# A change to a kernel

A Trainium2 kernel in raw Bass. Each change is traced through the code before it is run; then its result is given, and at the end why.

## The inputs

From the reference program:

~~~python
kernel_name = 'mk_xattn_seq_d4_seqx_r8_47b00c'
~~~

The reference program's inputs, by name, type and shape:

~~~text
x: float32 [16, 56, 256]
ctx_1024: float32 [16, 1500, 128]
pos_1xS: int32 [1, 56]
mask_BxS2_bk0: bool [16, 1500]
mask_BxS_ik0: int32 [16, 56]
L0_xattn_W_mem: float32 [256, 128]
L0_xattn_W_gate: float32 [256, 512]
L0_xattn_b_gate: float32 [256]
L0_xattn_norm_w: float32 [256]
L1_xattn_ln_q_g: float32 [256]
L1_xattn_ln_q_b: float32 [256]
L1_xattn_Wq: float32 [256, 1024]
L1_xattn_Wkv: float32 [128, 2048]
L1_xattn_Wo: float32 [1024, 256]
L1_xattn_attn_gate: float32 [1]
L1_xattn_ln_ff_g: float32 [256]
L1_xattn_ln_ff_b: float32 [256]
L1_xattn_W1: float32 [256, 1024]
L1_xattn_W2: float32 [1024, 256]
L1_xattn_ff_gate: float32 [1]
L2_xattn_ln_in_w: float32 [256]
L2_xattn_ln_post_attn_w: float32 [256]
L2_xattn_ln_post_cross_w: float32 [256]
L2_xattn_v_qkv: float32 [256, 768]
L2_xattn_l_qkv: float32 [256, 768]
L2_xattn_v_dense: float32 [256, 256]
L2_xattn_l_dense: float32 [256, 256]
L2_xattn_cq_w: float32 [256, 128]
L2_xattn_ckv_w: float32 [128, 256]
L2_xattn_cdense_w: float32 [128, 256]
L2_xattn_v_gate: float32 [256, 688]
L2_xattn_v_up: float32 [256, 688]
L2_xattn_v_down: float32 [688, 256]
L2_xattn_l_gate: float32 [256, 688]
L2_xattn_l_up: float32 [256, 688]
L2_xattn_l_down: float32 [688, 256]
L3_xattn_ln_q_g: float32 [256]
L3_xattn_ln_q_b: float32 [256]
L3_xattn_Wq: float32 [256, 1024]
L3_xattn_Wkv: float32 [128, 2048]
L3_xattn_Wo: float32 [1024, 256]
L3_xattn_attn_gate: float32 [1]
L3_xattn_ln_ff_g: float32 [256]
L3_xattn_ln_ff_b: float32 [256]
L3_xattn_W1: float32 [256, 1024]
L3_xattn_W2: float32 [1024, 256]
L3_xattn_ff_gate: float32 [1]
~~~

## The kernel

This version passes the check below. Parts that the changes do not touch are left out, as marked.

~~~python
import numpy as np
import concourse.bass as bass
from concourse import mybir
from concourse.alu_op_type import AluOpType as ALU
from contextlib import ExitStack
F32 = mybir.dt.float32
F32R = mybir.dt.float32r
BF16 = mybir.dt.bfloat16
U8 = mybir.dt.uint8
I32 = mybir.dt.int32
ACT = mybir.ActivationFunctionType
AX = mybir.AxisListType
B, S, D, C, KEYS = 16, 56, 256, 128, 1500
PAD = 64
TOKENS = B * S
NT = TOKENS // 128
TILES = (range(0, 4), range(4, NT))
HEADS = 16
HQ = HEADS * S
RT = HQ // 128
KP, KT = 125, 12
CH = 3
CHK = KEYS // CH
QUAD = 4 * S
PAIR = 2 * S
# ... lines 26 to 42 left out
ENGINES = 4
class Steps:
    def __init__(self, sem):
        self.sem, self.n = sem, 0
# ... lines 47 to 49 left out
class Passed:
    def __init__(self, e):
        self.e, self.most = e, {}
    def wait_ge(self, sem, value):
        if value > self.most.get(sem.name, 0):
            self.most[sem.name] = value
            self.e.wait_ge(sem, value)
class Products:
# ... lines 58 to 64 stand in the diff
        return len(self.who) - 1
def tokens(arr, k, half):
    return arr[:, k, HALF * S * half:HALF * S * (half + 1)]
# ... lines 68 to 71 left out
def build(nc, io, out):
    with ExitStack() as ctx:
        def sem(name):
            return ctx.enter_context(nc.semaphore(name))
        def sbuf(name, width, dt=F32, scope=ctx):
            return scope.enter_context(nc.sbuf_tensor(name, [128, width], dt))[:, :]
        psum = [ctx.enter_context(nc.psum_tensor(f"bank{i}", [128, 512], F32)) for i in range(8)]
        X = sbuf("x_nat", NT * D).rearrange("p (t d) -> p t d", t=NT)
# ... lines 80 to 82 left out
        QO_flat = sbuf("q_and_o", B * HQ)
# ... lines 84 to 88 left out
        ident = sbuf("ident", 128)
# ... lines 90 to 92 left out
        mean_var = sbuf("mean_var", NT * 2).rearrange("p (t s) -> p t s", t=NT)
        st = sbuf("row_stats", 8 * NT).rearrange("p (a t) -> p a t", t=NT)
# ... lines 95 to 104 left out
        A = sbuf("area", 12 * TOKENS, scope=dense)
        W = sbuf("weights", 10240, scope=dense)
        XN = sbuf("x_normed", 2 * NT * D, scope=dense).rearrange("p (k t d) -> p k t d", k=2, t=NT)
# ... lines 108 to 116 left out
        def parts(name, width):
# ... lines 118 to 139 left out
        sbuf("to_wo_b", KT * C, scope=loaded)
        wo_low_b = sbuf("wo_low_b", 2 * D, F32R, scope=loaded)
        loaded.close()
        KTs = [KT_high, [sbuf(f"keys_T_low{i}", KEYS, F32R, scope=att) for i in range(2)]]
        KNs = [KN_high, [sbuf(f"keys_nat_low{i}", KT * C, F32R, scope=att) for i in range(2)]]
        att.close()
# ... lines 146 to 152 stand in the diff
        n_rc = sbuf("n_recip", 2 * 8, scope=narrow).rearrange("p (a u) -> p a u", a=2)
        n_rcT = sbuf("n_recip_T", 2 * S, scope=narrow)
        n_own = sbuf("n_own", QUAD, scope=narrow)
        n_sum = sbuf("n_sum", S, scope=narrow)
        n_rows = sbuf("n_recip_rows", S, scope=narrow)
        CK = [sbuf(f"n_keys{i}", KEYS, scope=narrow) for i in range(2)]
# ... lines 159 to 200 left out
        ff_rows = QO_flat[:, 2048:2048 + NT * D].rearrange("p (t d) -> p t d", t=NT)
# ... lines 202 to 210 left out
        wcq, wck, wcv, wcd = w3(8960, 2, C), value_w[:, 0:C], value_w[:, C:2 * C], value_w[:, 2 * C:2 * C + D]
        wgu = W[:, 0:8 * II].rearrange("p (x n) -> p x n", x=8)
        wdown = w3(8 * II, 12, D)
        QKT = QO_flat[:, 0:4 * (TOKENS + 8)].rearrange("p (k n) -> p k n", k=4)
        VB = QO_flat[:, 4096:8192].rearrange("p (b j c) -> p b j c", b=B, j=8)
        KB = [QO_flat[:, at:at + 4 * HALF_ROWS].rearrange("p (b k n) -> p b k n", b=2, k=2)
# ... lines 217 to 222 stand in the diff
        OT = A[:, 4096:4096 + 2 * TOKENS].rearrange("p (k n) -> p k n", k=2)
        cqT = QO_flat[:, 4 * KT * QUAD:4 * KT * QUAD + B * S]
# ... lines 225 to 231 stand in the diff
        s_made, s_emptied_act, s_emptied_dve = sem("s_made"), sem("s_emptied_act"), sem("s_emptied_dve")
        prod = Products(s_made, {"act": s_emptied_act, "dve": s_emptied_dve})
        s_l0_kt = [sem(f"s_l0_keysT{i}") for i in range(4)]
# ... lines 235 to 246 left out
        s_stat, s_row, s_root, s_row_act = sem("s_stats"), sem("s_rows"), sem("s_root"), sem("s_rows_act")
# ... lines 248 to 261 left out
        s_n_pa, s_n_pd, s_n_pv = sem("s_n_p_act"), sem("s_n_p_dve"), sem("s_n_sums")
        s_n_rt, s_n_rtc, s_n_rr = sem("s_n_recip_T"), sem("s_n_recip_T_out"), sem("s_n_recip_rows")
        s_n_own, s_n_sum, s_n_out, s_n_zero = sem("s_n_own"), sem("s_n_sum"), sem("s_n_out"), sem("s_n_zero")
        s_n_rrc = sem("s_n_recip_rows_out")
        def join(e, on, n):
            e.drain().then_inc(s_join, 1)
            on.wait_ge(s_join, ENGINES * n)
        turn = [0]
        def either():
            turn[0] += 1
            return ("act", "dve")[turn[0] % 2]
        stat_steps, row_steps = Steps(s_stat), Steps(s_row)
        root_steps, row_act_steps = Steps(s_root), Steps(s_row_act)
        cut_steps, ao_high_steps = Steps(s_cut), Steps(s_ao_high)
        w_cut_steps, ff_whole_steps = Steps(s_w_cut), Steps(s_ff_whole)
# ... lines 277 to 284 stand in the diff
            def plan(self, h):
                for _ in TILES[h]:
                    self.stat.append(stat_steps.step(2 if self.kind == "layer" else 1))
                self.var.append(row_steps.step())
                self.root.append(root_steps.step())
                self.rstd.append(row_steps.step())
                self.mask.append([row_steps.step() for _ in range(2)] if self.masked else [])
# ... lines 292 to 306 stand in the diff
        mc_prod = [prod.take("dve") for _ in range(NT)]
        mcT_prod = {(k, h): prod.take("act") for k in range(2) for h in range(2)}
        gate_prod = [prod.take("dve") for _ in range(NT)]
        sq_steps, l0_var, l0_root, l0_rstd, x_ready = [], [], [], [], []
# ... lines 311 to 317 stand in the diff
                        l0_var.append(row_steps.step())
                        l0_root.append(root_steps.step())
                        l0_rstd.append(row_steps.step())
                        x_ready.extend(row_steps.step() for _ in TILES[h])
                    self.q_norm.plan(h)
                self.q_norm.turn(0)
            def plan(self):
# ... lines 325 to 327 left out
                for half in range(2):
                    for j in range(9):
# ... lines 330 to 335 left out
                        for hh in range(2):
                            if j:
                                self.absorbed[j - 1, half, hh] = prod.take(either())
                                self.order.append(("absorbed", j - 1, half, hh))
                self.value = {(j, half): prod.take("dve") for half in range(2) for j in range(8)}
                self.ao_high = {x: ao_high_steps.step() for x in self.value}
# ... lines 342 to 348 stand in the diff
                self.wo.append(prod.take("dve"))
                self.up, self.ff_whole, self.ff_cut = {}, {}, {}
                for half in range(2):
# ... lines 352 to 367 left out
        in_norm = g1.next_norm
        in_norm.turn(1)
        cross_norm = norm("rms", "L2_ln_post_cross_w", None, False)
        cq_prod = []
# ... lines 372 to 406 stand in the diff
        def dve_rows(e, on, n, h):
            ts = tiles_of(h)
            on.wait_ge(*n.stat[TILES[h][-1]])
            src, eps, scale = ((mean_var[:, ts, 1], 1e-5, 1.0) if n.kind == "layer"
                               else (st[:, 3, ts], 1e-6, 1.0 / D))
            e.tensor_scalar(st[:, 0, ts], src, scale, eps, ALU.mult, ALU.add).then_inc(s_row, 1)
            on.wait_ge(*n.root[h])
            e.reciprocal(st[:, 2, ts], st[:, 1, ts]).then_inc(s_row, 1)
            on.wait_ge(*n.rstd[h])
            if n.masked:
                on.wait_ge(s_flags, 3)
                for m in range(2):
                    e.tensor_tensor(st[:, 4 + m, ts], st[:, 2, ts], expert[:, m, ts], ALU.mult).then_inc(s_row, 1)
# ... lines 420 to 430 stand in the diff
            for (m, k), i in n.parts[h].items():
                at = 2 + k if n.kind == "layer" else 2 * m + k
                yield i, XT[:, at, 512 * h:512 * h + width], width, k
        def dve_norm_out(e, on, n, h):
            for i, dst, width, k in turned(n, h):
                on.wait_ge(*prod.made[i])
                e.tensor_scalar(dst, bank(i)[:, 0:width], vec(n.g, k), None, ALU.mult).then_inc(s_emptied_dve, 1)
        def act_root(e, on, var, h):
            ts = tiles_of(h)
            on.wait_ge(*var[h])
            e.activation(st[:, 1, ts], st[:, 0, ts], ACT.Sqrt).then_inc(s_root, 1)
        def act_masked_rows(e, on, n, h):
# ... lines 443 to 449 stand in the diff
                e.activation(dst, bank(i)[:, 0:width], ACT.Identity, scale=vec(n.g, k),
                             bias=vec(n.bias, k)).then_inc(s_emptied_act, 1)
        def cut(e, on, steps, high, low, whole):
            e.tensor_scalar(high, whole, 1.0, 1.0, ALU.mult, ALU.mult).then_inc(steps[0][0], 1)
            on.wait_ge(*steps[0])
            e.tensor_tensor(low, whole, high.bitcast(F32), ALU.subtract).then_inc(steps[1][0], 1)
        def dve_norm_cut(e, on, n, h):
            for i, whole, width, k in turned(n, h):
                on.wait_ge(*prod.emptied[i])
                cols = slice(512 * h, 512 * h + width)
                cut(e, on, n.cut[h][k], XT_r[:, k, cols], XT_r[:, 2 + k, cols], whole)
        def norm_out(on, n, h):
            for i in n.parts[h].values():
                on.wait_ge(*prod.emptied[i])
# ... lines 464 to 469 left out
        def dve_stats(e, on, n, t):
            if n.kind == "layer":
                e.bn_stats(mv[:, t, :], X[:, t, :]).then_inc(s_stat, 1)
                on.wait_ge(s_stat, n.stat[t][1] - 1)
# ... lines 474 to 480 stand in the diff
                i = products[t]
                on.wait_ge(*prod.made[i])
                if gate is None:
                    x = e.tensor_tensor(X[:, t, :], bank(i)[:, 0:D], X[:, t, :], ALU.add)
                else:
                    x = e.scalar_tensor_tensor(X[:, t, :], bank(i)[:, 0:D], gates[:, gate:gate + 1], X[:, t, :],
                                               ALU.mult, ALU.add)
                x.then_inc(s_emptied_dve, 1)
                if n:
                    on.wait_ge(*prod.emptied[i])
                    dve_stats(e, on, n, t)
        def empty(e, on, i, me, dst, src, scale):
# ... lines 493 to 495 left out
            if me == "act":
                e.activation(dst, src, ACT.Copy, scale=scale).then_inc(s_emptied_act, 1)
            else:
                e.tensor_scalar(dst, src, scale, None, ALU.mult).then_inc(s_emptied_dve, 1)
        def pe_q0(e, on):
            on.wait_ge(s_w["l0"], 48)
            for half, i in enumerate(q0_prod):
# ... lines 503 to 505 left out
                x.then_inc(s_made, 1)
# ... lines 507 to 518 left out
        def sp_l0_keysT(e, on):
            for b in range(B):
                if b >= 4:
                    on.wait_ge(s_sc, 3 * ((b - 4) // 2 + 1))
                e.dma_start(kt0[b % 4], io["ctxT"][b]).then_inc(s_l0_kt[b % 4], 16)
# ... lines 524 to 661 left out
        def dve_l0_gate(e, on):
# ... lines 663 to 665 left out
            def gate(t):
# ... lines 667 to 705 left out
        def pe_queries(e, on, g):
            norm_out(on, g.q_norm, 0)
            on.wait_ge(s_w[f"l{g.l}a"], 32)
            for kind, *at in g.order:
# ... lines 710 to 723 left out
                else:
# ... lines 725 to 727 left out
                    on.wait_ge(*prod.emptied[g.q[j, half]])
                    e.matmul(bank(i)[:, 0:HALF * S], g_wkT[64 * hh:64 * hh + 64, j, :],
                             qT[64 * hh:64 * hh + 64, j, HALF * S * half:HALF * S * (half + 1)],
                             start=True, stop=True).then_inc(s_made, 1)
# ... lines 732 to 746 left out
        def pool_wq(e, on, g):
            on.wait_ge(s_w[f"l{g.l}q"], 16)
            for k in range(2):
                cut(e, on, g.wq_cut[k], wq_high[g.l][k], wq_low[:, k, :], g_wq[:, k, :])
        class Cross:
            def __init__(self, n):
                self.n = n
                self.u0, self.g0, self.b0 = n * U, n * G, n * B
# ... lines 755 to 804 left out
        def sp_wo(e, on, x, l):
# ... lines 806 to 808 left out
            e.dma_start(wo_a.rearrange("p (k n) -> p k n", k=6), wo[:, 0:6, :]).then_inc(s_w[f"l{l}o"], 16)
            e.dma_start(wo_b.rearrange("p (k n) -> p k n", k=2), wo[:, 6:8, :]).then_inc(s_w[f"l{l}o"], 16)
        def sp_cross(e, on, x, first):
            def keysT(b):
                if b >= 2:
                    on.wait_ge(*x.scores((b - 1) * RT - 1, 2))
                e.dma_start(kt_raw[b % 2], io["ctxT"][b]).then_inc(s_ktl[b % 2], 16)
# ... lines 816 to 820 left out
            def mask(b):
                if b:
                    on.wait_ge(*x.mask(b - 1))
                e.dma_start(mask_raw, io["mask"][b:b + 1, :].to_broadcast([128, KEYS])).then_inc(s_ml, 16)
# ... lines 825 to 827 left out
            else:
                mask(1)
                for b in range(2, B):
# ... lines 831 to 837 stand in the diff
                g, b = group_of(u), u // RT
                lo = column(u)
# ... lines 840 to 896 left out
        def act_cross(e, on, x):
            for s in range(U + 1):
                u = s - 1
                if u >= 0:
# ... lines 901 to 904 left out
                    for c in range(CH):
                        on.wait_ge(*x.transposed(u, c))
                        e.copy(PTs[0][g % 2][0:KP, 4 * c:4 * c + 4, lo:lo + 128],
                               psum[3 + c][0:KP, :].rearrange("p (k r) -> p k r", k=4)).then_inc(s_eh, 1)
                    if units_of(g)[-1] == u:
# ... lines 910 to 913 left out
                        e.copy(inverse[g % 2][:, 0:n], psum[6 + g % 2][:, 0:n]).then_inc(s_in, 1)
# ... lines 915 to 918 left out
        def dve_cross(e, on, x):
            def maxima(u):
# ... lines 921 to 933 left out
                e.tensor_reduce(mx[:, u % 4, 3:4], mx[:, u % 4, 0:3], AX.X, ALU.max, negate=True).then_inc(s_nx, 1)
            def o_out(g):
# ... lines 936 to 940 left out
                e.tensor_tensor(QO[:, b, lo:lo + n], acc[:, 0:n], inverse[g % 2][:, 0:n], ALU.mult).then_inc(s_ov, 1)
# ... lines 942 to 1021 left out
        def pe_gated(e, on, g, after):
# ... lines 1023 to 1035 left out
            def onto_tokens(t, i, low, w):
                bank_free(on, i)
                at = slice(128 * t, 128 * t + 128)
# ... lines 1039 to 1073 left out
        def act_gated(e, on, g, after):
# ... lines 1075 to 1080 left out
            for (j, half), i in g.up.items():
# ... lines 1082 to 1089 left out
                e.activation(tokens(ao_high, j, half), bank(i)[:, 0:HALF * S], ACT.Gelu).then_inc(s_emptied_act, 1)
            if after:
                join(e, on, after)
        def dve_gated(e, on, g, after):
# ... lines 1094 to 1106 left out
            for (j, half), i in g.up.items():
# ... lines 1108 to 1110 left out
                on.wait_ge(*prod.emptied[i])
# ... lines 1112 to 1126 left out
        def pool_gated(e, on, g, after):
            on.wait_ge(s_w[f"l{g.l}u"], 16)
            for k in range(2):
                cut(e, on, g.w1_cut[k], w1_r[0][:, k, :], w1_r[1][:, k, :], g_w1[:, k, :])
            on.wait_ge(s_w[f"l{g.l}d"], 16)
# ... lines 1132 to 1137 left out
        def sp_experts(e, on):
            e.dma_start(types, io["types"]).then_inc(s_types, 16)
            e.dma_start(pos[0:S, :], io["pos"].to_broadcast([S, S])).then_inc(s_types, 16)
            e.dma_start(table[0:S, :], io["rope"]).then_inc(s_types, 16)
            e.dma_start(tidx[0:S, :], io["index"]).then_inc(s_types, 16)
            e.dma_start(head16, io["head16"]).then_inc(s_types, 16)
            e.dma_start(head4, io["head4"]).then_inc(s_types, 16)
            e.dma_start(pick[0:8], io["pick"]).then_inc(s_types, 16)
            e.dma_start(causal, io["causal"]).then_inc(s_types, 16)
            on.wait_ge(*prod.made[g1.up[7, 1]])
            for m, n in enumerate("vl"):
                e.dma_start(wqkv[:, 2 * m:2 * m + 2, :],
                            io[f"L2_{n}_qkv"].rearrange("(k p) n -> p k n", p=128)).then_inc(s_w["l2q"], 16)
                e.dma_start(wden[:, 2 * m:2 * m + 2, :],
                            io[f"L2_{n}_dense"].rearrange("(k p) n -> p k n", p=128)).then_inc(s_w["l2q"], 16)
        def sp_l2a(e, on):
            on.wait_ge(*prod.made[g1.down[NT - 1]])
            w = s_w["l2a"]
            e.dma_start(wcq, io["L2_cq_w"].rearrange("(k p) n -> p k n", p=128)).then_inc(w, 16)
            e.dma_start(value_w[:, 0:2 * C], io["L2_ckv_w"]).then_inc(w, 16)
            e.dma_start(wcd, io["L2_cdense_w"]).then_inc(w, 16)
        def dve_flags(e, on):
            on.wait_ge(s_types, 128)
            e.tensor_scalar(st[:, 6:8, :], types, 1.0, None, ALU.is_equal).then_inc(s_flags, 1)
            on.wait_ge(s_flags, 1)
            e.tensor_tensor(expert[:, 0, :], st[:, 6, :], st[:, 7, :], ALU.mult).then_inc(s_flags, 1)
            on.wait_ge(s_flags, 2)
            e.tensor_scalar(expert[:, 1, :], expert[:, 0, :], -1.0, 1.0, ALU.mult, ALU.add).then_inc(s_flags, 1)
# ... lines 1166 to 1174 left out
        def pe_rope(e, on, i):
# ... lines 1176 to 1181 left out
            x.then_inc(s_made, 1)
        def pool_background(e, on, g):
            e.memset(QO_flat[:, 4096:8192], 0.0).then_inc(s_back, 1)
            for x in SS_flat:
                e.memset(x, 0.0).then_inc(s_back, 1)
# ... lines 1187 to 1193 stand in the diff
            on.wait_ge(s_w["l2q"], 64)
            def queries_keys(t):
                on.wait_ge(s_rot, 3 * t)
                if t == TILES[1][0]:
                    norm_out(on, in_norm, 1)
# ... lines 1199 to 1202 left out
            def values(p):
                on.wait_ge(s_sco, p - 2)
                on.wait_ge(s_val_out, 4 * p)
                for b in range(2):
                    at = PAIR * p + S * b
# ... lines 1208 to 1213 left out
            def turn(t):
                on.wait_ge(s_rot_sum, t + 1)
                on.wait_ge(s_turned_out, t)
                for k in range(4):
                    x = e.transpose(front_bank(F_TURN)[:, 128 * k:128 * k + 128],
                                    rotA[t % 2][:, 128 * k:128 * k + 128], ident)
                x.then_inc(s_turned, 1)
            def scores(p):
                if p == 0:
                    on.wait_ge(*prod.emptied[g1.down[NT - 1]])
# ... lines 1224 to 1228 left out
                for k in range(2):
                    for b in range(2):
                        at = PAIR * p + S * b
# ... lines 1232 to 1241 left out
            def sums(p):
# ... lines 1243 to 1245 left out
                for b in range(2):
                    for j in range(8):
                        at = 64 * (2 * (j // 4) + b)
# ... lines 1249 to 1283 left out
            on.wait_ge(s_w["l2a"], 48)
# ... lines 1285 to 1287 left out
            for half, i in enumerate(cq_prod):
# ... lines 1289 to 1295 left out
                x.then_inc(s_made, 1)
# ... lines 1297 to 1336 left out
        def dve_front(e, on):
# ... lines 1338 to 1341 left out
            def rotate(t):
                on.wait_ge(s_qk, t + 1)
                on.wait_ge(s_turned, t - 1)
                e.tensor_tensor(rotA[t % 2].rearrange("p (h c) -> p h c", c=HD2), qk, turn_table(t, 0, HD2),
                                ALU.mult).then_inc(s_rot, 1)
                for d in range(2):
                    e.tensor_tensor(
# ... lines 1349 to 1351 left out
                        ALU.mult).then_inc(s_rot, 1)
            def shift(t):
# ... lines 1354 to 1363 left out
                e.tensor_reduce(self_st[:, t % 2, 0, :], rows, AX.X, ALU.max).then_inc(s_s1, 1)
                on.wait_ge(s_s1, 4 * t + 3)
                e.tensor_tensor(rows, rows, self_spread(self_st[:, t % 2, 0, :]), ALU.subtract).then_inc(s_s1, 1)
            def normalise(t):
                rows = SS[t % 2][:, :, 0:S]
                on.wait_ge(s_se, t + 1)
                e.tensor_reduce(self_st[:, t % 2, 1, :], rows, AX.X, ALU.add).then_inc(s_s2, 1)
# ... lines 1371 to 1373 left out
                e.tensor_tensor(rows, rows, self_spread(self_st[:, t % 2, 2, :]), ALU.mult).then_inc(s_s2, 1)
            def residual(t):
                on.wait_ge(s_den, t + 1)
                for m in range(2):
                    on.wait_ge(s_res, 2 * t + m)
                    e.scalar_tensor_tensor(X[:, t, :], front_bank(F_DENSE)[:, D * m:D * m + D], expert[:, m, t:t + 1],
                                           X[:, t, :], ALU.mult, ALU.add).then_inc(s_res, 1)
# ... lines 1381 to 1403 left out
        def pool_front(e, on):
            on.wait_ge(*prod.made[g1.down[NT - 1]])
            e.memset(QKT[:, :, TOKENS:TOKENS + 8], 0.0).then_inc(s_pad, 1)
            for s in range(PAIRS + 1):
                if s:
# ... lines 1409 to 1411 left out
                    for k in range(2):
                        for b in range(2):
                            at = PAIR * p + S * b
                            e.tensor_tensor(
# ... lines 1416 to 1418 left out
                                ALU.mult).then_inc(s_sq, 1)
# ... lines 1420 to 1423 left out
        SLOTS = 6 * B
        QUADS = 2 * B
# ... lines 1426 to 1431 left out
        def n_maximum(s, r):
            return s_n_mx, 4 * s + r + 1
        def n_exp(quad, r):
            return s_n_ex, 4 * quad + r + 1
        def n_filled(quad, t):
            return s_n_tr, 12 * quad + t + 1
        def n_fill_out(quad, t):
            return (s_n_pd, 3 * quad + t // 4 + 1) if t % 4 == 3 else (s_n_pa, 9 * quad + t - t // 4 + 1)
        def n_fills(on, quad, upto):
            last = [t for t in range(upto + 1) if t % 4 == 3]
            if last:
                on.wait_ge(*n_fill_out(quad, last[-1]))
# ... lines 1444 to 1449 stand in the diff
            return ((s - 10) // 6, 4 * ((s - 10) % 6)) if s >= 10 and (s - 10) % 6 < 3 else (B, 0)
        def n_products_of(s):
            b, j = s // 6 + 1, s % 6
            return [(b, 2 * j - 2), (b, 2 * j - 1)] if 1 <= j <= 3 and b < B else []
        def sp_narrow(e, on):
            for b in range(B):
                if b == 1:
                    on.wait_ge(s_join, ENGINES * J["l2q"])
                if b >= 2:
                    on.wait_ge(s_n_prod, 6 * (b - 1))
                e.dma_start(KT2[b % 2], io["ctxT"][b]).then_inc(s_n_ctx[b % 2], 16)
        def pe_narrow(e, on):
            def product(b, i):
# ... lines 1463 to 1474 left out
                else:
                    for k in range(4):
                        at = (4 * (i - 3) + k) * KP
# ... lines 1478 to 1480 left out
            def scores(s):
# ... lines 1482 to 1484 left out
                for r in range(4):
                    if s:
                        on.wait_ge(*n_maximum(s - 1, r))
# ... lines 1488 to 1492 left out
            def fill(quad, t):
                r, x = t // 3, t % 3
                on.wait_ge(*n_exp(quad, r))
                ahead = 12 * quad + t - 2
                if ahead >= 0:
                    on.wait_ge(*n_fill_out(ahead // 12, ahead % 12))
                else:
                    on.wait_ge(*n_prod_out(0, 4 + t))
                for k in range(4):
                    at = (4 * x + k) * KP
# ... lines 1503 to 1505 left out
            def sums(b, lo):
# ... lines 1507 to 1516 left out
                if lo + 2 == KT:
                    m.then_inc(s_n_pv, 1)
            def recip_T(b):
                on.wait_ge(s_n_rc, 2 * b + 2)
                on.wait_ge(*n_prod_out(min(b + 2, B - 1), 4))
                e.transpose(psum[7][0:8, 0:PAIR], n_rc[0:PAIR, b % 2, :],
                            ident[0:PAIR, 0:PAIR]).then_inc(s_n_rt, 1)
# ... lines 1524 to 1529 left out
            on.wait_ge(s_w["l2a"], 48)
            for i in range(6):
                product(0, i)
            for s in range(SLOTS + 7):
                quad, ts = n_fills_of(s)
# ... lines 1535 to 1540 stand in the diff
                        fill(quad, ts[2 * half + 1])
                    if made:
                        product(*made[half])
                    if b < B:
                        sums(b, lo + 2 * half)
                if 10 <= s and (s - 10) % 6 == 0 and b < B:
# ... lines 1547 to 1552 stand in the diff
            if i < 3:
                if b >= 2:
                    on.wait_ge(*n_scored(6 * (b - 1) - 1, 3))
                dst, src = CK[b % 2][:, i * CHK:(i + 1) * CHK], at_bank[:, 0:CHK]
            else:
                if b >= 3:
                    on.wait_ge(s_n_pv, b - 2)
# ... lines 1560 to 1565 left out
        def n_fill(e, on, quad, t):
            b, hh, r, x = quad // 2, quad % 2, t // 3, t % 3
            on.wait_ge(*n_filled(quad, t))
            if b >= 2:
                on.wait_ge(s_n_pv, b - 1)
# ... lines 1571 to 1576 left out
        def act_narrow(e, on):
# ... lines 1578 to 1586 left out
            for s in range(SLOTS + 7):
# ... lines 1588 to 1591 left out
                if 0 <= quad < QUADS:
                    for t in ts[0:3]:
                        n_fill(e, on, quad, t)
                if 0 <= done < QUADS and s % 3 == 0:
# ... lines 1596 to 1601 stand in the diff
                    on.wait_ge(s_n_rr, b)
                    e.copy(n_rcT[0:8, :], psum[7][0:8, 0:PAIR]).then_inc(s_n_rtc, 1)
        def dve_narrow(e, on):
            def maxima(s):
                quad, c = s // 3, s % 3
                for r in range(4):
                    on.wait_ge(*n_scored(s, r))
                    n = 4 * quad + r - 10
                    if n >= 0:
                        on.wait_ge(*n_filled(n // 4, 3 * (n % 4) + 2))
# ... lines 1612 to 1617 left out
                if c == 2:
                    on.wait_ge(*n_maximum(s, 3))
# ... lines 1620 to 1627 left out
            def output(b):
                on.wait_ge(s_n_pv, b + 1)
                own = n_own.rearrange("p (h q) -> p h q", h=4)
                e.tensor_tensor(own, psum[6][:, 0:QUAD].rearrange("p (h q) -> p h q", h=4),
                                head4.rearrange("p (h o) -> p h o", o=1).to_broadcast([128, 4, S]),
                                ALU.mult).then_inc(s_n_own, 1)
                on.wait_ge(s_n_own, b + 1)
# ... lines 1635 to 1640 stand in the diff
            for s in range(SLOTS + 7):
                quad, ts = n_fills_of(s)
                if s % 3 == 0 and 0 <= s // 3 - 2 < QUADS:
# ... lines 1644 to 1646 left out
                if s < SLOTS:
                    maxima(s)
                for b, i in n_products_of(s)[0:1]:
# ... lines 1650 to 1655 stand in the diff
                    on.wait_ge(s_n_out, b)
                    e.tensor_copy(n_rows, psum[7][:, 384:384 + S]).then_inc(s_n_rrc, 1)
            output(B - 1)
        def pool_narrow(e, on):
            e.memset(n_zeros, 0.0).then_inc(s_n_zero, 1)
            for b in range(B):
                if b >= 2:
                    on.wait_ge(*n_scored(6 * (b - 1) - 1, 3))
                e.tensor_tensor(
                    n_q[b % 2].rearrange("p (h q) -> p h q", h=4),
# ... lines 1666 to 1703 stand in the diff
                for a, name in enumerate(("gate", "up")):
                    i = gu_prod[name, m, n, half]
                    bank_free(on, i)
                    for k in range(2):
                        x = e.matmul(bank(i)[0:rows, 0:HALF * S], wgu[:, 4 * m + 2 * a + k, i0:i0 + rows],
# ... lines 1709 to 1714 stand in the diff
                for half in halves(t):
                    on.wait_ge(*prod.emptied[gu_prod["up", 1, last, half]])
                bank_free(on, i)
                for m in range(2):
                    for n, (_, rows) in enumerate(IT):
                        x = e.matmul(bank(i)[:, 0:D], HT[0:rows, 6 * m + n, 128 * t:128 * t + 128],
                                     wdown[0:rows, 6 * m + n, :], start=(m == 0 and n == 0),
                                     stop=(m == 1 and n == last))
# ... lines 1723 to 1729 stand in the diff
                    on.wait_ge(*prod.made[i])
                    e.activation(tokens(HT[0:rows], 6 * m + n, half), bank(i)[0:rows, 0:HALF * S],
                                 ACT.Silu).then_inc(s_emptied_act, 1)
            act_root(e, on, g3.q_norm.var, 0)
# ... lines 1734 to 1742 stand in the diff
                i = gu_prod["up", m, n, half]
                dst = tokens(HT[0:rows], 6 * m + n, half)
                on.wait_ge(*prod.made[i])
                on.wait_ge(*prod.emptied[gu_prod["gate", m, n, half]])
                e.tensor_tensor(dst, bank(i)[0:rows, 0:HALF * S], dst, ALU.mult).then_inc(s_emptied_dve, 1)
# ... lines 1748 to 1753 left out
        def sync(e):
            on = Passed(e)
            w = s_w["l0"]
            e.dma_start(w_mem, io["W_mem"].rearrange("(k p) c -> p k c", p=128)).then_inc(w, 16)
            e.dma_start(XT[:, 0:2, :], io["xT"]).then_inc(w, 16)
            e.dma_start(ident, io["ident"]).then_inc(w, 16)
            sp_l0_keysT(e, on)
            sp_l0_gate(e, on)
            on.wait_ge(s_join, ENGINES * J["l0"])
# ... lines 1763 to 1766 left out
            on.wait_ge(s_join, ENGINES * J["l1"])
            sp_gated_b(e, on, 1)
            sp_experts(e, on)
# ... lines 1770 to 1775 stand in the diff
            sp_cross(e, on, layers[1], False)
            sp_wo(e, on, layers[1], 3)
            on.wait_ge(s_join, ENGINES * J["l3"])
            sp_gated_b(e, on, 3)
            on.wait_ge(s_join, ENGINES * J["l3ff"])
            e.dma_start(out, X).then_inc(s_out, 16)
            on.wait_ge(s_out, 16)
        def tensor(e):
# ... lines 1784 to 1787 left out
            pe_transposes(e, on, g1.q_norm, 0)
            pe_queries(e, on, g1)
            pe_cross(e, on, layers[0], g1)
            join(e, on, J["l1"])
# ... lines 1792 to 1799 stand in the diff
            join(e, on, J["l3"])
            pe_gated(e, on, g3, J["l3ff"])
        def scalar(e):
# ... lines 1803 to 1810 left out
            act_root(e, on, g1.q_norm.var, 1)
            out_queries(e, on, g1, "act")
            act_cross(e, on, layers[0])
            join(e, on, J["l1"])
# ... lines 1815 to 1822 stand in the diff
            join(e, on, J["l3"])
            act_gated(e, on, g3, J["l3ff"])
        def vector(e):
# ... lines 1826 to 1830 left out
            dve_cross(e, on, layers[0])
            join(e, on, J["l1"])
# ... lines 1833 to 1840 stand in the diff
            join(e, on, J["l3"])
            dve_gated(e, on, g3, J["l3ff"])
        def gpsimd(e):
# ... lines 1844 to 1848 left out
            pool_cross(e, on, layers[0], g1)
            join(e, on, J["l1"])
# ... lines 1851 to 1857 stand in the diff
            pool_gated(e, on, g3, J["l3ff"])
        with nc.Block() as block:
# ... lines 1860 to 1866 left out
def kernel(**inputs):
# ... lines 1868 to 1912 left out
    io = {n: nc.dram_tensor(f"in_{n}", v.shape, mybir.dt.from_np(v.dtype), kind="ExternalInput").ap()
# ... lines 1914 to 1919 left out
~~~

## The check

Each version is built for the chip and then run in the instruction-level simulator with its race detector on. The run must end, and the outputs must be finite and agree with the reference within bounds. A version can fail by a data race, a semaphore race, a deadlock, NaN or inf, wrong values, a read of memory that it has not written, or a refusal by the build. The simulator fills memory that was never written with NaN and refuses most reads of bytes that still belong to an earlier tile. The race detector takes semaphore waits and drains, with what follows from them, as order. Queue order serves between TensorE's matmuls and transposes, except in the row-tile case below; on another engine it does not order a compute instruction's write after an earlier compute instruction's read, whatever the distance. It also counts as data races, when nothing orders them, two engines on one PSUM bank and 32-partition quadrant, reads included; two matmuls from different row tiles of one tiling mode into one bank and quadrant; and two Pool instructions in which different Q7 cores both read or both write the same 16 partitions, the cores being counted from each operand's start partition. A wait on an engine's compute instruction covers its earlier compute instructions. Most reads of SBUF or PSUM bytes last written under another tensor's name are refused, padding included.

## Change 1, to the kernel above

~~~diff
--- before.py
+++ after.py
@@ -58,7 +58,13 @@
     def __init__(self, made, emptied):
         self.made_steps, self.emptied_steps = Steps(made), {k: Steps(s) for k, s in emptied.items()}
         self.who, self.made, self.emptied = [], [], []
-    def take(self, who):
+        self.banks, self.ahead, self.last = [], [], {}
+    def take(self, who, at=None):
+        if at is None:
+            at = (self.banks[-1] + 1) % 8 if self.banks else 0
+        self.ahead.append(self.last.get(at))
+        self.last[at] = len(self.who)
+        self.banks.append(at)
         self.who.append(who)
         self.made.append(self.made_steps.step())
         self.emptied.append(self.emptied_steps[who].step())
@@ -146,7 +152,7 @@
         narrow = ExitStack()
         n_scores = [sbuf(f"n_scores{i}", KEYS, scope=narrow) for i in range(10)]
         n_p_T = [x.rearrange("p (r k n) -> p r k n", r=4, k=KT)
-                 for x in (QO_flat[:, 0:4 * KT * QUAD], sbuf("n_p_T", 4 * KT * QUAD, scope=narrow))]
+                 for x in (sbuf("n_p_T", 4 * KT * QUAD, scope=narrow), QO_flat[:, 0:4 * KT * QUAD])]
         n_q = [sbuf(f"n_q{i}", QUAD, scope=narrow) for i in range(2)]
         n_zeros = sbuf("n_zeros", CHK, BF16, scope=narrow)
         n_st = sbuf("n_stats", 2 * 4 * 5, scope=narrow).rearrange("p (a r x) -> p a r x", a=2, r=4)
@@ -217,6 +223,8 @@
               for at in (8192, 8192 + 4 * HALF_ROWS)]
         SS_flat = [QO_flat[:, at:at + 1024] for at in (11776, 12800)]
         SS = [x.rearrange("p (h k) -> p h k", h=HEADS) for x in SS_flat]
+        late_rows = A[:, 8448:8448 + 8 * D].rearrange("p (m t d) -> p m t d", m=2, t=4)
+        late_squares = A[:, 10496:10752]
         rotA = [A[:, i * 512:(i + 1) * 512] for i in range(2)]
         rotB = [A[:, 1024 + i * 512:1024 + (i + 1) * 512] for i in range(2)]
         ST = [A[:, at:at + 1024].rearrange("p (j r) -> p j r", j=8) for at in (2048, 3072)]
@@ -225,7 +233,7 @@
         cxT = QO_flat[:, 4 * KT * QUAD + B * S:4 * KT * QUAD + 2 * B * S]
         HT = A.rearrange("p (x n) -> p x n", x=12)
         s_join = sem("s_join")
-        s_w = {n: sem(f"s_w_{n}") for n in ("l0", "l0b", "l1q", "l1a", "l1o", "l1u", "l1d", "l2q", "l2a", "l2b", "l3q", "l3a", "l3o",
+        s_w = {n: sem(f"s_w_{n}") for n in ("l0", "l0b", "l1q", "l1a", "l1o", "l1u", "l1d", "l2q", "l2a", "l2v", "l2l", "l2b", "l3q", "l3a", "l3o",
                                         "l3u", "l3d")}
         s_const, s_out = sem("s_const"), sem("s_out")
         s_q0_zeroed = sem("s_q0_zeroed")
@@ -277,8 +285,9 @@
         def high_low(steps):
             return steps.step(), steps.step()
         class Norm:
-            def __init__(self, kind, g, bias, masked, place):
-                self.kind, self.g, self.bias, self.masked, self.place = kind, g, bias, masked, place
+            def __init__(self, kind, g, bias, masked, place, squares):
+                self.kind, self.g, self.bias, self.masked = kind, g, bias, masked
+                self.place, self.squares = place, squares
                 self.cut = [{}, {}]
                 self.stat, self.var, self.root, self.rstd, self.mask = [], [], [], [], []
                 self.rows, self.parts = [[], []], [{}, {}]
@@ -292,15 +301,19 @@
                 self.rows[0] += [row_steps.step() for _ in TILES[h]]
                 if self.masked:
                     self.rows[1] += [row_act_steps.step() for _ in TILES[h]]
-            def turn(self, h):
+            def turn(self, h, at=None):
                 for m in range(2 if self.masked else 1):
                     for k in range(2):
-                        self.parts[h][m, k] = prod.take("act" if self.bias else "dve")
+                        self.parts[h][m, k] = prod.take("act" if self.bias else "dve", at)
+                        at = None
             def plan_cut(self, h):
                 for k in range(2):
                     self.cut[h][k] = high_low(cut_steps)
-        def norm(kind, g, bias, masked, place=None):
-            x = Norm(kind, g, bias, masked, place or [XN[:, 0], XN[:, 1]])
+        def rows_of(x):
+            return [x[:, t, :] for t in range(NT)]
+        def norm(kind, g, bias, masked, place=None, squares=None):
+            x = Norm(kind, g, bias, masked, place or [rows_of(XN[:, 0]), rows_of(XN[:, 1])],
+                     squares or rows_of(XN[:, 1]))
             x.plan(0), x.plan(1)
             return x
         q0_prod = [prod.take(either()) for _ in range(2)]
@@ -311,7 +324,7 @@
         class Gated:
             def __init__(self, l):
                 self.l = l
-                self.q_norm = Norm("layer", f"L{l}_ln_q_g", f"L{l}_ln_q_b", False, [XN[:, 0]])
+                self.q_norm = Norm("layer", f"L{l}_ln_q_g", f"L{l}_ln_q_b", False, [rows_of(XN[:, 0])], None)
                 for h in range(2):
                     if l == 1:
                         sq_steps.extend(stat_steps.step() for _ in TILES[h])
@@ -342,7 +355,7 @@
                 self.wo_cut = [high_low(w_cut_steps) for _ in wo_parts]
                 self.w1_cut = [high_low(w_cut_steps) for _ in range(2)]
                 self.w2_cut = high_low(w_cut_steps)
-                self.ff_norm = norm("layer", f"L{self.l}_ln_ff_g", f"L{self.l}_ln_ff_b", False, [ff_rows])
+                self.ff_norm = norm("layer", f"L{self.l}_ln_ff_g", f"L{self.l}_ln_ff_b", False, [rows_of(ff_rows)])
                 self.ff_norm.plan_cut(0)
                 self.wo = [prod.take("dve") for _ in range(NT - 1)]
                 self.ff_norm.turn(0)
@@ -372,35 +385,42 @@
         for h in range(2):
             cross_norm.turn(h)
             cq_prod.append(prod.take("dve"))
-        cd_prod = [prod.take("dve") for _ in range(NT)]
-        post_norm = norm("rms", "L2_ln_post_attn_w", None, True)
-        post_norm.turn(0)
+        cd_prod = [prod.take("dve", t) for t in TILES[0]]
+        post_norm = norm("rms", "L2_ln_post_attn_w", None, True,
+                         [[late_rows[:, m, t, :] if t in TILES[0] else XN[:, m, t, :] for t in range(NT)]
+                          for m in range(2)], [late_squares] * NT)
+        post_norm.turn(0, 0)
+        cd_prod += [prod.take("dve") for _ in TILES[1][:-1]]
         gu_prod, gu_order = {}, []
         for half in range(2):
             for m in range(2):
                 for n in range(len(IT)):
                     if (half, m, n) == (0, 0, 2):
+                        cd_prod.append(prod.take("dve", 7))
+                        gu_order.append(("cd",))
+                    if (half, m, n) == (0, 0, 5):
                         post_norm.turn(1)
                         gu_order.append(("turn", 1))
                     gu_order.append(("gu", m, n, half))
-                    gu_prod["gate", m, n, half] = prod.take("act")
+                    at = 0 if (half, m, n) == (0, 0, 0) else None
+                    gu_prod["gate", m, n, half] = prod.take("act", at)
                     gu_prod["up", m, n, half] = prod.take("dve")
         dn_prod = [prod.take("dve") for _ in range(NT - 1)]
         g3 = Gated(3)
         dn_prod.append(prod.take("dve"))
         g3.plan()
-        J = {"q0": 1, "l0": 2, "l1": 3, "l2q": 4, "l2": 5, "l3": 6, "l3ff": 7}
+        J = {"q0": 1, "l0": 2, "l1": 3, "l2q": 4, "l3": 5, "l3ff": 6}
         def bank(i):
-            return psum[i % 8]
+            return psum[prod.banks[i]]
         def bank_free(on, i):
-            if i >= 8:
-                on.wait_ge(*prod.emptied[i - 8])
+            if prod.ahead[i] is not None:
+                on.wait_ge(*prod.emptied[prod.ahead[i]])
         def pe_transposes(e, on, n, h):
             for (m, k), i in n.parts[h].items():
                 bank_free(on, i)
                 for j, t in enumerate(TILES[h]):
                     on.wait_ge(*n.rows[m][t])
-                    x = e.transpose(bank(i)[:, 128 * j:128 * j + 128], n.place[m][:, t, 128 * k:128 * k + 128], ident)
+                    x = e.transpose(bank(i)[:, 128 * j:128 * j + 128], n.place[m][t][:, 128 * k:128 * k + 128], ident)
                 x.then_inc(s_made, 1)
         def tiles_of(h):
             return slice(TILES[h][0], TILES[h][-1] + 1)
@@ -420,11 +440,11 @@
                 on.wait_ge(*n.mask[h][0])
             for t in TILES[h]:
                 if n.kind == "layer":
-                    x = e.tensor_scalar(n.place[0][:, t, :], X[:, t, :], mean_var[:, t, 0:1], st[:, 2, t:t + 1],
+                    x = e.tensor_scalar(n.place[0][t], X[:, t, :], mean_var[:, t, 0:1], st[:, 2, t:t + 1],
                                         ALU.subtract, ALU.mult)
                 else:
                     a = 4 if n.masked else 2
-                    x = e.tensor_scalar(n.place[0][:, t, :], X[:, t, :], st[:, a, t:t + 1], None, ALU.mult)
+                    x = e.tensor_scalar(n.place[0][t], X[:, t, :], st[:, a, t:t + 1], None, ALU.mult)
                 x.then_inc(s_row, 1)
         def turned(n, h):
             width = 128 * len(TILES[h])
@@ -443,7 +463,7 @@
             act_root(e, on, n.var, h)
             on.wait_ge(*n.mask[h][1])
             for t in TILES[h]:
-                e.activation(n.place[1][:, t, :], X[:, t, :], ACT.Copy, scale=st[:, 5, t:t + 1]).then_inc(s_row_act, 1)
+                e.activation(n.place[1][t], X[:, t, :], ACT.Copy, scale=st[:, 5, t:t + 1]).then_inc(s_row_act, 1)
         def act_norm_out(e, on, n, h):
             for i, dst, width, k in turned(n, h):
                 on.wait_ge(*prod.made[i])
@@ -474,7 +494,7 @@
                 e.bn_aggr(mean_var[:, t, :], mv[:, t, :]).then_inc(s_stat, 1)
             else:
                 e.tensor_tensor_reduce(
-                    out=XN[:, 1, t, :], in0=X[:, t, :], in1=X[:, t, :], scale=1.0, scalar=0.0,
+                    out=n.squares[t], in0=X[:, t, :], in1=X[:, t, :], scale=1.0, scalar=0.0,
                     op0=ALU.mult, op1=ALU.add, accum_out=st[:, 3, t:t + 1]).then_inc(s_stat, 1)
         def dve_residual(e, on, products, gate, n, tiles):
             for t in tiles:
@@ -831,7 +851,7 @@
                     mask(b), keysT(b), keys(b)
         def pe_cross(e, on, x, gated):
             last = gated.absorbed[7, 1, 1]
-            product_in = {i % 8: i for i in range(last - 7, last + 1)}
+            product_in = {prod.banks[i]: i for i in range(last - 7, last + 1)}
             def bank_empty(k):
                 on.wait_ge(*prod.emptied[product_in[k]])
             def scores(u):
@@ -1187,7 +1207,7 @@
         PAIRS = B // 2
         FRONT = NT + 4
         def front_bank(k):
-            return psum[(in_norm.parts[0][0, 0] + k) % 8]
+            return psum[(prod.banks[in_norm.parts[0][0, 0]] + k) % 8]
         F_DENSE, F_QK, F_TURN, F_VAL, F_SCORES, F_WEIGHTS = 0, 1, 2, 3, 4, 6
         def pe_front(e, on):
             norm_out(on, in_norm, 0)
@@ -1444,6 +1464,8 @@
             on.wait_ge(*n_fill_out(quad, upto - 1 if upto % 4 == 3 else upto))
         def n_unit(quad, r):
             return n_scores[(4 * quad + r) % 10]
+        def n_last_in(k):
+            return max(u for u in range(4 * QUADS) if u % 10 == k)
         def n_fills_of(s):
             return (s - 4) // 3, range(4 * ((s - 4) % 3), 4 * ((s - 4) % 3) + 4)
         def n_sums_of(s):
@@ -1535,6 +1557,10 @@
                 made, (b, lo) = n_products_of(s), n_sums_of(s)
                 if s < SLOTS:
                     scores(s)
+                if s == SLOTS:
+                    for r, t in enumerate(TILES[0]):
+                        on.wait_ge(*n_maximum(SLOTS - 1, r))
+                        pe_cd(e, on, t)
                 for half in range(2):
                     if 0 <= quad < QUADS:
                         fill(quad, ts[2 * half])
@@ -1547,6 +1573,12 @@
                     recip_T(b)
                 if 10 <= s and (s - 10) % 6 == 1 and b < B:
                     recip_rows(b)
+                if s == SLOTS + 4:
+                    pe_transposes(e, on, post_norm, 0)
+                if s == SLOTS + 5:
+                    n_fills(on, QUADS - 1, 11)
+                    for t in TILES[1][:-1]:
+                        pe_cd(e, on, t)
         def n_product_out(e, on, b, i):
             at_bank = n_prod_bank(b, i)
             on.wait_ge(s_n_prod, 6 * b + i + 1)
@@ -1596,6 +1628,8 @@
                     exp(done, 1)
                 for b, i in n_products_of(s)[1:]:
                     n_product_out(e, on, b, i)
+                if s == SLOTS + 3:
+                    act_masked_rows(e, on, post_norm, 0)
                 b, lo = n_sums_of(s)
                 if b < B and lo == 0:
                     on.wait_ge(s_n_rt, b + 1)
@@ -1635,6 +1669,7 @@
                 e.tensor_reduce(n_sum, n_own.rearrange("p (h q) -> p q h", h=4), AX.X, ALU.add).then_inc(s_n_sum, 1)
                 on.wait_ge(s_n_sum, b + 1)
                 e.tensor_tensor(cxT[:, S * b:S * b + S], n_rows, n_sum, ALU.mult).then_inc(s_n_out, 1)
+            late_residuals = [TILES[0][0:2], TILES[0][2:3], TILES[0][3:4], (), (), (), ()]
             on.wait_ge(s_n_zero, 1)
             for i in (0, 2, 4):
                 n_product_out(e, on, 0, i)
@@ -1650,6 +1685,13 @@
                     n_product_out(e, on, b, i)
                 if 0 <= quad < QUADS:
                     n_fill(e, on, quad, ts[3])
+                if s >= SLOTS and late_residuals[s - SLOTS]:
+                    on.wait_ge(*n_filled(n_last_in(9) // 4, 3 * (n_last_in(9) % 4) + 2))
+                    dve_residual(e, on, cd_prod, None, post_norm, late_residuals[s - SLOTS])
+                if s == SLOTS + 3:
+                    dve_rows(e, on, post_norm, 0)
+                if s == SLOTS + 5:
+                    dve_norm_out(e, on, post_norm, 0)
                 b, lo = n_sums_of(s)
                 if b < B and lo == 8:
                     on.wait_ge(s_n_rr, b + 1)
@@ -1666,38 +1708,34 @@
                     cqT[:, S * b:S * b + S].rearrange("p (o q) -> p o q", o=1).to_broadcast([128, 4, S]),
                     head4.rearrange("p (h o) -> p h o", o=1).to_broadcast([128, 4, S]), ALU.mult).then_inc(s_n_q, 1)
         def sp_l2b(e, on):
-            on.wait_ge(s_join, ENGINES * J["l2"])
-            w = s_w["l2b"]
+            on.wait_ge(s_n_pv, B - 1)
+            on.wait_ge(*n_filled(n_last_in(9) // 4, 3 * (n_last_in(9) % 4) + 2))
             for m, x in enumerate("vl"):
                 for n, name in enumerate(("gate", "up")):
                     at = 4 * m + 2 * n
                     e.dma_start(wgu[:, at:at + 2, :],
-                                io[f"L2_{x}_{name}"].rearrange("(k p) n -> p k n", p=128)).then_inc(w, 16)
+                                io[f"L2_{x}_{name}"].rearrange("(k p) n -> p k n", p=128)).then_inc(s_w[f"l2{x}"], 16)
+            w = s_w["l2b"]
+            for m, x in enumerate("vl"):
                 e.dma_start(wdown[:, 6 * m:6 * m + 5, :],
                             io[f"L2_{x}_down"][0:640, :].rearrange("(k p) n -> p k n", p=128)).then_inc(w, 16)
                 e.dma_start(wdown[0:II - 640, 6 * m + 5, :], io[f"L2_{x}_down"][640:II, :]).then_inc(w, 16)
-        def pe_l2post(e, on):
-            for t, i in enumerate(cd_prod):
-                bank_free(on, i)
-                e.matmul(bank(i)[:, 0:D], cxT[:, 128 * t:128 * t + 128], wcd, start=True,
-                         stop=True).then_inc(s_made, 1)
-            pe_transposes(e, on, post_norm, 0)
-        def act_l2post(e, on):
-            for h in range(2):
-                act_masked_rows(e, on, post_norm, h)
-        def dve_l2post(e, on):
-            for h in range(2):
-                dve_residual(e, on, cd_prod, None, post_norm, TILES[h])
-                dve_rows(e, on, post_norm, h)
-            dve_norm_out(e, on, post_norm, 0)
+        def pe_cd(e, on, t):
+            i = cd_prod[t]
+            bank_free(on, i)
+            on.wait_ge(s_n_out, (128 * t + 127) // S + 1)
+            e.matmul(bank(i)[:, 0:D], cxT[:, 128 * t:128 * t + 128], wcd, start=True, stop=True).then_inc(s_made, 1)
         def pe_mlp(e, on):
             norm_out(on, post_norm, 0)
-            on.wait_ge(s_w["l2b"], 128)
             for kind, *at in gu_order:
                 if kind == "turn":
                     pe_transposes(e, on, post_norm, 1)
                     continue
+                if kind == "cd":
+                    pe_cd(e, on, NT - 1)
+                    continue
                 m, n, half = at
+                on.wait_ge(s_w[f"l2{'vl'[m]}"], 32)
                 i0, rows = IT[n]
                 if half:
                     norm_out(on, post_norm, 1)
@@ -1709,6 +1747,7 @@
                                      tokens(XT, 2 * m + k, half), start=(k == 0), stop=(k == 1))
                     x.then_inc(s_made, 1)
             last = len(IT) - 1
+            on.wait_ge(s_w["l2b"], 64)
             for t, i in enumerate(dn_prod):
                 if t == NT - 1:
                     pe_transposes(e, on, g3.q_norm, 0)
@@ -1723,7 +1762,9 @@
                 x.then_inc(s_made, 1)
         def act_mlp(e, on):
             for kind, *at in gu_order:
-                if kind == "gu":
+                if kind == "cd":
+                    act_masked_rows(e, on, post_norm, 1)
+                elif kind == "gu":
                     m, n, half = at
                     rows = IT[n][1]
                     i = gu_prod["gate", m, n, half]
@@ -1734,9 +1775,14 @@
             act_norm_out(e, on, g3.q_norm, 0)
             act_root(e, on, g3.q_norm.var, 1)
         def dve_mlp(e, on):
+            dve_residual(e, on, cd_prod, None, post_norm, TILES[1][:-1])
             for kind, *at in gu_order:
                 if kind == "turn":
                     dve_norm_out(e, on, post_norm, 1)
+                    continue
+                if kind == "cd":
+                    dve_residual(e, on, cd_prod, None, post_norm, TILES[1][-1:])
+                    dve_rows(e, on, post_norm, 1)
                     continue
                 m, n, half = at
                 rows = IT[n][1]
@@ -1770,6 +1816,7 @@
             sp_l2a(e, on)
             sp_narrow(e, on)
             sp_l2b(e, on)
+            on.wait_ge(s_n_pv, B)
             sp_cross(e, on, layers[1], True)
             on.wait_ge(*prod.made[gu_prod["up", 1, len(IT) - 1, 1]])
             sp_gated_a(e, on, 3)
@@ -1792,8 +1839,6 @@
             pe_gated(e, on, g1, None)
             pe_front(e, on)
             pe_narrow(e, on)
-            join(e, on, J["l2"])
-            pe_l2post(e, on)
             pe_mlp(e, on)
             pe_queries(e, on, g3)
             pe_cross(e, on, layers[1], g3)
@@ -1815,8 +1860,6 @@
             act_gated(e, on, g1, None)
             act_front(e, on)
             act_narrow(e, on)
-            join(e, on, J["l2"])
-            act_l2post(e, on)
             act_mlp(e, on)
             out_queries(e, on, g3, "act")
             act_cross(e, on, layers[1])
@@ -1833,8 +1876,6 @@
             dve_gated(e, on, g1, None)
             dve_front(e, on)
             dve_narrow(e, on)
-            join(e, on, J["l2"])
-            dve_l2post(e, on)
             dve_mlp(e, on)
             out_queries(e, on, g3, "dve")
             dve_cross(e, on, layers[1])
@@ -1851,7 +1892,6 @@
             pool_gated(e, on, g1, None)
             pool_front(e, on)
             pool_narrow(e, on)
-            join(e, on, J["l2"])
             pool_wq(e, on, g3)
             pool_cross(e, on, layers[1], g3)
             join(e, on, J["l3"])
~~~

### Trace

1. Hunks in order.
- `Products.take` gains `at` and records `banks`, `ahead`, `last`.
- `n_p_T` swaps its two halves: even batches use the narrow tensor, odd batches use `QO_flat`.
- `late_rows` is A[8448:10496] and `late_squares` is A[10496:10752].
- `s_w` gains "l2v" and "l2l".
- `Norm` gets `squares`, and `place` becomes lists of tiles.
- The `cd`, post-norm and gate/up products are replanned. J loses "l2".
- `bank`, `bank_free`, `product_in` and `front_bank` use the recorded banks.
- The PE, ACT and DVE narrow loops take in the cd products, residuals and post norm.
- `sp_l2b` waits on `s_n_pv` and `n_filled`. `sp_cross` waits on `s_n_pv` B. The l2 joins go.

2. Does the plan give the banks that the waits assume? cd 0..3 take 0..3. `turn(0, 0)` passes 0 once and then None, so the parts take 0..3. cd 4 and 5 take 4 and 5. Gate/up n=0 takes 0, 1 and n=1 takes 2, 3. cd 6 takes 7. n=2 takes 0, 1; n=3 takes 2, 3; n=4 takes 4, 5; turn(1) takes 6, 7, 0, 1. From there on the order is sequential, so the eight products in `product_in` still have eight distinct banks.

3. Do counter orders match the plan? PE issues cd 0..3 at s=96, transposes at s=100, cd 4 and 5 at s=101, then `gu_order` with cd 6 after two gate/up pairs and turn(1) before n=5. That is the order of `take`. DVE empties cd 0..3, four parts at s=101, cd 4 and 5, two ups, cd 6, and so on: also the plan. The rows, root and stat steps still run half 0, then half 1. `s_made` and `s_emptied_*` therefore keep their meanings.

4. Narrow uses PSUM outside `Products`. Can a cd product hit a live bank?
- Banks 0..3: `on.wait_ge(*n_maximum(SLOTS - 1, r))` precedes each of cd 0..3. It is the same kind of wait as precedes the next score in bank r. Part of `scores` and `maxima` is left out.
- Banks 4 and 5: the last fills are quad 31, s=97..99. `n_fills(on, QUADS - 1, 11)` waits for t=11 on DVE and t=10 on ACT, which covers the fill copies.
- Bank 7: cd 6 waits `s_n_out` for 895//56+1 = 16, so output(15) is done, and it follows the copy out of `psum[7]`. ACT's copy of the transposed reciprocals precedes `recip_rows`.
- Bank 6: first reused by turn(1), after that same wait. Output(15) has read `psum[6]` by then.

5. Is cxT complete for each product? t=3 needs columns to 511 and waits for 10 outputs, 560 columns. t=4 waits 639//56+1 = 12; t=5 waits 767//56+1 = 14, 784 columns against 768 needed. t=6 needs all 16. The columns are written before each read.

6. Is there a cycle?
- s=96: DVE does its fill of quad 30, then waits for unit 119 (quad 29, t=11, issued by PE at s=93) and for cd 0 and 1. PE issues the cds before its fills at s=96, and they need only maxima(95) from DVE's s=95 and earlier outputs.
- s=99: DVE's `dve_rows` needs ACT's root, and ACT's root needs the variance DVE has just issued. ACT's own fills and exponentials stand before the root and depend on DVE work already issued.
- s=100: PE sends recip_T(15), then waits for rows of both masks.
- s=101: DVE waits for those transposes; PE's recip_rows needs ACT's copy of s=100.
- s=102: DVE waits `s_n_rr` 16, sent at s=101.
- Output(15) comes after the loop, before DVE enters `dve_mlp`, and cd 6 needs it only in `pe_mlp`. No cycle appears.

7. Memory overlays: where do late_rows fall? The base of narrow is left out. The constants fit a base 3584 columns below A, with each score buffer padded to 1504 columns: slot 8 starts at -3584+12032 = 8448, exactly `late_rows`. Slot 9 is then 9952..11456 and reaches W[0:704], and the narrow `n_p_T` runs 11456..22208. This is an inference. Slot 8 last holds unit 118, slot 9 unit 119. `n_last_in(9)` is 119, giving `n_filled(29, 11)`, and PE order includes unit 118. DVE waits on it before `late_squares`; ACT's rows follow through the mask step.

8. Can wgu and wdown land on live data? They cover slot 9's tail and the narrow `n_p_T`. Batch 14 has index 0, the narrow tensor; batch 15 is in `QO_flat`. `s_n_pv` >= 15 says sums(14) is done, and `n_filled` covers slot 9. The swap is what makes B-1 enough. The reverse side is batch 0 filling the narrow tensor over `wcq` and XN: its fills follow scores, which follow the cq products on PE, so those reads have finished. Batch 1 in QO comes still later.

9. One `late_squares` buffer serves all tiles on DVE. Are the repeated writes ordered? `on.wait_ge(*prod.emptied[i])` stands before each `dve_stats`, and the residual of tile t+1 is queued after the stats of tile t, so the wait covers them. Nobody reads it. HT's use of those bytes is x=11, half 1, after `norm_out(on, post_norm, 1)`. HT over `late_rows` in half 0 follows PE's transposes.

10. XN tiles 4..6 still overlay n_q, n_zeros and CK on the inferred layout. Their writes start after cd 6, which PE issues after every score, product and sum, and after all maxima. The small buffers of output(15), n_own to n_rows, fall around XN[1] tiles 0..1, which are no longer written; this is why tiles 0..3 moved to A.

11. Removed joins: `sp_cross` waits `s_n_pv` B, so all PE reads of keys and P are over. Its targets were already written while the MLP ran, so they lie outside A, W and XN, and output(15)'s buffers do not. Pool goes to `pool_wq`, held by `s_w["l3q"]`. `out_queries` writes to QO follow PE products after cd 6. The join numbers close up to 5 and 6 by name.

12. Weight counts: two DMAs of 16 per expert give 32 on l2v and l2l; four give 64 on l2b. All match the waits. `late_residuals` has seven entries for s=96..102. Operands keep their engines: DVE and ACT write SBUF, and PE writes PSUM.

13. Weighing: no fault was found. The riskiest new access is the wgu load over the narrow `n_p_T` and score slot 9 while batch 15 is still running; `on.wait_ge(s_n_pv, B - 1)` with the `n_filled` wait closes it. The residual doubt is a data race from the unseen base of narrow or from left-out lines. The forecast is a pass.

Verdict before the run: it passes the check (chance of passing: 80 in 100).

### Result

The version passed the check. It also gave the right result on a Trainium2 chip.

## Why change 1 passed

A near version deadlocked:

~~~text
DeadlockException: Deadlock detected!
simulate(): machine quiescent with 57 timeline(s) still parked — deadlock:
  core 0 I-1160: parked on SemWait { wait: SyncWait { sync_type: semaphore, id: 113, ant_name: Some("s_w_l3q"), wait_mode: sem_ge_imm, wait_value: Some(16), wait_reg: None }, receive_overhead_ns: 35 }
  core 0 I-16770: parked on SemWait { wait: SyncWait { sync_type: semaphore, id: 122, ant_name: Some("s_emptied_act"), wait_mode: sem_ge_imm, wait_value: Some(54), wait_reg: None }, receive_overhead_ns: 29 }
[cut]
~~~

From that version to this one:

~~~diff
--- before.py
+++ after.py
@@ -1762,7 +1762,8 @@
                 x.then_inc(s_made, 1)
         def act_mlp(e, on):
-            act_masked_rows(e, on, post_norm, 1)
             for kind, *at in gu_order:
-                if kind == "gu":
+                if kind == "cd":
+                    act_masked_rows(e, on, post_norm, 1)
+                elif kind == "gu":
                     m, n, half = at
                     rows = IT[n][1]
~~~

The order that could most easily have broken is ACT's order inside `act_mlp`. For half 1, `act_masked_rows` starts with `act_root(e, on, n.var, h)`, and that waits for the variance row which DVE issues in `dve_rows(e, on, post_norm, 1)`. DVE issues it at the "cd" entry, after the first two "up" products. Each of those waits for `prod.emptied[gu_prod["gate", m, n, half]]`, a step of the shared `s_emptied_act` that is reached only when ACT has issued the Silu of that gate.

The near version called `act_masked_rows(e, on, post_norm, 1)` before the loop. ACT then waited for DVE's variance, while DVE waited for the Silu of gate n=0 that stood behind ACT's wait. This version makes the call under `if kind == "cd":`, so ACT issues the Silus of n=0 and n=1 first and the cycle is gone.

The message fits. The wait on `s_emptied_act` for 54 is likely DVE's first "up", or PE reusing bank 0 for gate n=2; the message does not say which. The wait on `s_w_l3q` for 16 is likely `pool_wq`, which follows as a consequence. The rule comes from the code: each engine issues its list in order and stops at an unmet wait. The version given passed in the simulator and, separately, gave the right result on a chip.

The trace in hindsight. One placement is wrong: step 10 puts n_own to n_rows around XN[1] tiles 0..1, but on the layout the trace itself infers, n_own begins in tile 1, and n_sum and n_rows lie in tile 2. These are still tiles that are no longer written, so the step's conclusion stands. The pass rested on more than the trace closed, though. Step 3 compares PE's and DVE's orders with `gu_order` but never places ACT's half-1 `act_masked_rows`, and step 6 looks for cycles only through s=102 and the start of `dve_mlp`. The cycle of the near version lies beyond that, so the deciding order was not examined.

Recounted and correct: banks 0, 1, 2, 3 and 7 in step 2, the 10, 12, 14 and 16 outputs in steps 4 and 5, unit 119 as quad 29, t=11, and the 32 and 64 of step 12.

Steps 7, 8, 10 and 11 rest on an inferred base of the narrow buffers. The pass shows no fault arising there, but does not prove the addresses.

To carry over. When a late tile's product and norm move into an interleaved list that several engines follow, place every engine's half of that norm in the list, and check that no engine waits for it ahead of work which the producer needs first.
